# A change to a kernel

A Trainium2 kernel in raw Bass. Each change is traced through the code before it is run; then its result is given, and at the end why.

## The inputs

From the reference program:

~~~python
kernel_name = 'mk_adaln_attn_ffn_d1_seqx_r4_8f3e18'
~~~

The reference program's inputs, by name, type and shape:

~~~text
x: float32 [2, 1024, 256]
itok_Sx32_0_1023: int32 [1024, 32]
condB_uprev: float32 [2]
condB_tauraws: float32 [2]
cond_256: float32 [2, 64]
condB_bn2: float32 [2]
cond_1024: float32 [2, 256]
mask_SxS_bk0: bool [1024, 1024]
mask_Sx32_bk1: bool [1024, 32]
L0_cond_Wq: float32 [256, 256]
L0_cond_bq: float32 [256]
L0_cond_Wk: float32 [256, 256]
L0_cond_bk: float32 [256]
L0_cond_Wv: float32 [256, 256]
L0_cond_bv: float32 [256]
L0_cond_Wo: float32 [256, 256]
L0_cond_bo: float32 [256]
L0_attn_W_kqv: float32 [768, 256]
L0_attn_b_kqv: float32 [768]
L0_attn_W_proj: float32 [256, 256]
L0_attn_b_proj: float32 [256]
L0_cond2_tau_ctx: float32 []
L0_cond2_Wg: float32 [256, 512]
L0_cond2_bg: float32 [256]
L0_cond2_Wn1: float32 [64, 256]
L0_cond2_bn1: float32 [64]
L0_cond2_Wsoma: float32 [256, 256]
L0_cond2_bsoma: float32 [256]
L0_cond2_Wtemp: float32 [256, 256]
L0_cond2_btemp: float32 [256]
L0_cond2_Wout: float32 [256, 256]
L0_cond2_gamma: float32 [256]
L0_cond2_beta: float32 [256]
L0_ffn_router_w: float32 [8, 256]
L0_ffn_rg: float32 [8, 256, 1024]
L0_ffn_ru: float32 [8, 256, 1024]
L0_ffn_rd: float32 [8, 1024, 256]
L0_ffn_sg: float32 [256, 2048]
L0_ffn_su: float32 [256, 2048]
L0_ffn_sd: float32 [2048, 256]
~~~

## The kernel

This version passes the check below. Parts that the changes do not touch are left out, as marked.

~~~python
from contextlib import ExitStack
import concourse.bass as bass
from concourse import mybir
ALU = mybir.AluOpType
ACT = mybir.ActivationFunctionType
AX = mybir.AxisListType
F32 = mybir.dt.float32
BF16 = mybir.dt.bfloat16
U8 = mybir.dt.uint8
I32 = mybir.dt.int32
U32 = mybir.dt.uint32
P = 128
B, S, D, H = 2, 1024, 256, 16
DH = D // H
T = B * S
DC = D // P
NT = S // P
HALF = 512
NH = S // HALF
QUAD = 4
NQ = H // QUAD
# ... lines 22 to 25 left out
SPANS = P // K_SPARSE
SPAN = S // SPANS
# ... lines 28 to 30 left out
PARTS = 3
# ... lines 32 to 40 left out
I_R, I_S = 4 * D, 8 * D
CAP = max(int(1.25 * T / E), 1)
# ... lines 43 to 55 stand in the diff
CHUNKS = T // HALF
TPC = HALF // P
# ... lines 58 to 62 left out
CB = dict(ident=(0, P), neg_qk=(P, P), neg_kq=(2 * P, P), before=(3 * P, P), ones=(4 * P, P), iota=(5 * P, P))
CB_W = 6 * P
JOBS = [(att, b, q) for att, b in ((0, 0), (0, 1), (1, 0), (1, 1)) for q in range(NQ)]
class Signal:
    def __init__(self, handle, keys, step=1):
        self.handle, self.step = handle, step
        self.value = {k: (i + 1) * step for i, k in enumerate(keys)}
        self.total = len(self.value) * step
    def after(self, key):
        return self.handle, self.value[key]
    @property
    def end(self):
        return self.handle, self.total
class Psum:
# ... lines 77 to 80 left out
    def tile(self, key):
        return self.tiles[self.turn[key][0]]
    def filled(self, key):
        i, n = self.turn[key]
        return self.full[i], n + 1
    def emptied(self, key):
        i, n = self.turn[key]
        return self.empty[i], n + 1
# ... lines 89 to 93 left out
    def empty_sem(self, key):
        return self.empty[self.turn[key][0]]
class Waits:
    def __init__(self, engine):
        self.engine, self.known = engine, {}
    def wait_ge(self, mark):
        handle, value = mark
        if value > self.known.get(id(handle), 0):
# ... lines 102 to 113 stand in the diff
        if u[0] in BANKED:
            due = [(wait - 1, part) for wait, part in due]
# ... lines 116 to 122 stand in the diff
    return [("max", n, h, qt, half) for h in range(QUAD) for qt in range(NT) for half in range(NH)
            if not causal or half * HALF < (qt + 1) * P]
def max_width(u):
    _, n, _, qt, half = u
# ... lines 127 to 132 stand in the diff
    for u in items:
        out.append((lo + (hi - lo) * at / total, u))
        at += cost(u)
    return out
def cut(items, share, cost):
    total, at, k = sum(cost(u) for u in items), 0.0, 0
# ... lines 139 to 152 left out
def max_stream(n):
# ... lines 154 to 157 left out
    mine, after = of_job(n + 1), of_job(n + 2)
    if n:
        mine = cut(mine, 1 - LEAD, max_cost)[1]
    after = cut(after, 1 - LEAD, max_cost)[0]
    out = spread(mine, 0, LEAD, max_cost) if mine else []
    if n + 1 < len(JOBS):
        steps = finish(n + 1) + [None] + [("turn", n + 1)]
        out += [(LEAD + k / (QUAD * NT), u) for k, u in enumerate(steps) if u]
    return out + (spread(after, LEAD, 1, max_cost) if after else [])
def piece_units(n, kt):
# ... lines 168 to 187 stand in the diff
        if n + 2 < len(JOBS):
            plan.append(("stack", n + 2))
        values = [("v", att, b, kt) for kt in range(NT)] if q == 0 else []
        if (att, b, q) == (0, 1, 0):
            values.append(("w2load",))
        cost = [250 + S - first_of(att, u // QUAD) for u in range(QUAD * NT)]
        ends = [sum(cost[:u + 1]) / sum(cost) for u in range(QUAD * NT)]
# ... lines 195 to 202 stand in the diff
                plan += values[:2]
                values = values[2:]
# ... lines 205 to 226 stand in the diff
        plan.append(("o", n))
        if q % 2:
            extras += [("num", att, b, q // 2)] + GAP + [("inv", att, b, q // 2)] + GAP + [("times", att, b, q // 2)]
        if (att, b, q) == (1, 0, 0):
            plan.append(("mixload",))
        if (att, b, q) == (1, 0, 1):
# ... lines 233 to 240 stand in the diff
    plan = [("ctx", b)] + products("n1")
    for d in range(ND):
        plan += products("mod", d)
    for mc in range(DC):
# ... lines 245 to 247 left out
    for mc in range(DC):
        plan += products("soma", mc)
    for mc in range(DC):
# ... lines 251 to 258 left out
    plan = []
# ... lines 260 to 263 left out
        for _ in range(STEPS_PER_COLUMN):
# ... lines 265 to 268 left out
    plan = [("mixprep",)] + mix_plan(0)
# ... lines 270 to 298 left out
def build(nc, A, out):
    with ExitStack() as ctx:
        def sem(name):
            return ctx.enter_context(nc.semaphore(name))
        def signal(name, keys, step=1):
            return Signal(sem(name), keys, step)
        def sb(name, shape, dt=F32, scope=None):
            return (scope or ctx).enter_context(nc.sbuf_tensor("sb_" + name, shape, dt))
        def dram(name, shape, dt):
            return nc.dram_tensor(name, shape, dt, kind="Internal").ap()
# ... lines 309 to 311 left out
        count_d = dram("count_qk", [NT, P, S], BF16)
        countT_d = dram("count_kq", [NT, P, S], BF16)
# ... lines 314 to 320 left out
        def of(*kinds):
            return [u for u in PLAN if u[0] in kinds]
# ... lines 323 to 331 left out
                    keys += [("xT", u[1], c) for c in range(DC)]
            return keys
# ... lines 334 to 340 stand in the diff
        for u in TAIL:
            if u[0] == "down" and u[3] == 0:
                acc_keys.append(("acc", u[1], u[2]))
        BK = Psum(bank, [sem(f"bank_full{i}") for i in range(2)], [sem(f"bank_empty{i}") for i in range(2)], bank_uses())
        SC = Psum(wide[:2], [sem(f"wide_full{i}") for i in range(2)], [sem(f"wide_empty{i}") for i in range(2)],
# ... lines 346 to 350 left out
        C = {k: cb[:, a:a + n] for k, (a, n) in CB.items()}
        xT = sb("xT", [P, DC, T])
        weight = sb("weight", [P, NT, S])
# ... lines 354 to 382 left out
        def s1(name, shape, dt=F32):
            return sb(name, shape, dt, ph1)
        w_kqv = s1("w_kqv", [P, DC, 3 * D])
        wo = s1("w_o", [P, DC, D])
        bcol = s1("bias_cols", [P, 6, DC])
# ... lines 388 to 392 left out
        bias = s1("bias", [P, NT, S], BF16)
        prob = s1("prob", [P, N_PROB, S])
        v_aug = s1("v_aug", [P, NT, H, HB])
        o_raw = s1("o_raw", [P, 2, S])
        o_norm = s1("o_norm", [P, DC, S])
# ... lines 398 to 405 stand in the diff
        mrow = s1("mrow", [PARTS * QUAD, 1, S], BF16)
        idx_i = o_raw[:, 0, 0:SPAN].bitcast(I32)
        key_lo, key_hi = o_raw[:, 0, SPAN:2 * SPAN], o_raw[:, 0, 2 * SPAN:3 * SPAN]
# ... lines 409 to 411 left out
        fl = [flags[:, i, :] for i in range(10)]
        counts = prob[:, 0:4, :].rearrange("p a b -> p (a b)").bitcast(BF16).rearrange("p (k q) -> p k q", k=NT)
        hot_hi = bias[:].rearrange("p a b -> p (a b)").rearrange("p (t c) -> p t c", c=SPANS * NT)
        hots = [weight[:, 2 * i:2 * i + 2].rearrange("p a b -> p (a b)").bitcast(BF16)
# ... lines 416 to 430 stand in the diff
            (0, 1): [(o_norm[:, 1, k * HALF:(k + 1) * HALF], *late_parts[k]) for k in range(2)],
        }
        SPLIT[1, 0] = SPLIT[1, 1] = SPLIT[0, 1]
# ... lines 434 to 460 left out
        before = s2("before", [P, B * NT + 1, E], BF16)
# ... lines 462 to 479 left out
        expert_w = [w_slot(0), w_slot(1)]
        load = {k: signal(f"load_{k}", range(n), 16) for k, n in dict(
            cb=1, idx=3, cf=1, x0=1, x1=1, w1=1, w2=1, wo=1, small=3, mix=13, wproj=1, sg=1, su=1, sd=1).items()}
        zero_done = signal("zero_slots", range(4), 16)
        count_kq_done = signal("count_kq_stored", range(1), 16)
        count_qk_done = signal("count_qk_stored", range(NT), 16)
        parts_done = [signal(f"parts_store{k}", [(*u[1:], p) for u in of("third") if (u[4] * NH + u[5]) % 2 == k
                                                 for p in range(PARTS)], 16) for k in range(2)]
        stack_in = [signal(f"load_stack{k}", [(u[1], j) for u in of("stack") if u[1] % 3 == k
# ... lines 489 to 499 stand in the diff
        den_in = signal("load_den", [(*u, par) for u in PAIRS for par in range(2)], 16)
        inv_out = signal("store_inverse", PAIRS, 16)
# ... lines 502 to 505 left out
        pvdone = signal("pe_pv", of("pv"))
# ... lines 507 to 521 stand in the diff
        exp2_a = signal("act_exp", [u for u in of("score") if to_pool(*u[1:])])
        weigh_p = signal("pool_weigh", [u[1:] for u in of("score") if to_pool(*u[1:])])
        mix_d = signal("dve_mix", [u for u in of("gated", "inner", "temporal")])
# ... lines 525 to 554 left out
        for u in ATT:
            if u[0] == "score":
                prob_at[u[1:]] = len(prob_use)
                prob_use.append(("score", u[1], u[2] // QUAD))
        def prob_tile(key):
            return prob[:, prob_at[key] % N_PROB, :]
        def prob_vacant(key):
            i = prob_at[key] - N_PROB
            if i < 0:
                return [count_qk_done.end, count_kq_done.end, weight_d.after((0, NT - 1))] + parts_stored(0, 0)
            _, n, kt = prob_use[i]
            return [pvdone.after(LAST_OF_KT[n, kt])]
        OUTS = {(att, b): [u for u in of("resid" if att else "y") if u[1] == b] for att in range(2) for b in range(B)}
# ... lines 568 to 573 stand in the diff
        def parts_stored(att, b):
            return [parts_done[k].after((att, b, 1, DC - 1, k, PARTS - 1)) for k in range(2)]
# ... lines 576 to 588 left out
        def _(e):
# ... lines 590 to 604 left out
            for o in range(0, SLOTS, P * S * DC // D):
                n = min(P * S * DC // D, SLOTS - o)
                e.dma_start(slots_in[o:o + n, :].rearrange("(p k) n -> p (k n)", p=P),
                            zeros[:, 0:n * D // P]).then_inc(zero_done.handle, 16)
            e.dma_start(slots_out[SLOTS:SLOTS + 1, :], zeros[0:1, 0:D]).then_inc(zero_done.handle, 16)
            w.wait_ge(SC.emptied(COUNTED))
            e.dma_start(countT_d.rearrange("k p q -> p k q"), counts).then_inc(count_kq_done.handle, 16)
            for u in ATT:
                kind = u[0]
                if kind == "third":
# ... lines 615 to 622 stand in the diff
                    n = u[1]
                    att, b, q = JOBS[n]
                    i = n % 3
                    for mark in parts_stored(att, b):
                        w.wait_ge(mark)
# ... lines 628 to 638 left out
                    e.dma_start(stack_q[5 * DH:6 * DH, i].rearrange("d h t -> d (h t)"), one_part(0, 0, 1)).then_inc(sig, 16)
# ... lines 640 to 673 stand in the diff
                    for h in range(QUAD):
                        e.dma_start(stack_q[ROWS:ROWS_M, n % 3, h],
                                    mrow[h * PARTS:(h + 1) * PARTS, 0]).then_inc(mrow_done.handle, 16)
                elif kind == "o":
                    n = u[1]
                    if n >= 2:
                        was = PAIRS[n // 2 - 1]
                        w.wait_ge(num_in.after((*was, 1)))
# ... lines 682 to 684 left out
                elif kind == "num":
                    _, att, b, c = u
                    k = PAIRS.index(u[1:])
                    w.wait_ge(zero_done.end)
                    w.wait_ge(o_out.after(2 * k + 1))
                    if k:
                        w.wait_ge(inv_out.after(PAIRS[k - 1]))
# ... lines 692 to 698 stand in the diff
                        e.dma_start(o_norm[half_rows, c], src[:, 0:DH]).then_inc(num_in.handle, 16)
# ... lines 700 to 728 left out
            for u in TAIL:
# ... lines 730 to 739 left out
                elif kind == "fetch":
# ... lines 741 to 745 left out
                    rows = slots_in[x * CAP:(x + 1) * CAP, :]
# ... lines 747 to 749 left out
                elif kind == "eout":
                    x = u[1]
                    w.wait_ge(PV.emptied(("acc", "e", x)))
                    rows = slots_out[x * CAP:(x + 1) * CAP, :]
# ... lines 754 to 762 left out
        def _(e):
# ... lines 764 to 771 left out
            e.memset(o_norm[:], 0.0).then_inc(zeroed.handle, 1)
            w.wait_ge(zeroed.end)
            w.wait_ge(load["small"].end)
            for att in range(2):
                if att:
                    w.wait_ge(scaled.after("b0"))
                e.tensor_scalar(bcol[:, 2 * att], bcol[:, 2 * att], SCALE, None, ALU.mult).then_inc(scaled.handle, 1)
            w.wait_ge(scaled.after("b1"))
# ... lines 780 to 786 stand in the diff
                elif u[0] == "times":
                    w.wait_ge(num_in.after((*u[1:], 1)))
                    w.wait_ge(inv_in.after(u[1:]))
                    e.tensor_tensor(o_norm[:, u[3]], o_norm[:, u[3]], inv_b, ALU.mult).then_inc(times_p.handle, 1)
                elif u in exp2_a.value:
                    n, kt = u[1], u[2] // QUAD
# ... lines 793 to 822 left out
        def _(e):
# ... lines 824 to 831 left out
            for g in range(GROUPS):
                w.wait_ge(SC.filled(("count", g)))
                e.activation(counts.rearrange("p k (s t) -> p s k t", s=SPANS)[:, :, :, g * GROUP:(g + 1) * GROUP],
                             SC.tile(("count", g))[:].rearrange("p (t s k) -> p s k t", s=SPANS, k=NT),
                             ACT.Copy).then_inc(SC.empty_sem(("count", g)), 1)
            for u in ATT:
                kind = u[0]
                if kind == "product":
                    _, att, b, qk, mc, h = u
                    k = PRODUCTS[att, b].index(u)
                    done_k = parts_done[chain_set(u)]
                    w.wait_ge(scaled.after("b1"))
# ... lines 844 to 862 stand in the diff
                    top, rem, rem2 = (mneg[:, i] for i in range(3))
                    part = mpart[:, n % 2, :, :, k // 2].rearrange("p n h -> p h n")
                    if n >= 2:
                        w.wait_ge(BK.filled(("turn", n - 2)))
# ... lines 867 to 902 stand in the diff
                    first = first_of(JOBS[n][0], v // QUAD)
                    sc, p = SC.tile(u), prob_tile(u[1:])
                    w.wait_ge(SC.filled(u))
# ... lines 906 to 908 left out
                    for mark in prob_vacant(u[1:]):
                        w.wait_ge(mark)
# ... lines 911 to 932 left out
                elif kind == "y":
                    _, b, mc, half = u
# ... lines 935 to 940 left out
                    e.activation(y1[:, mc, half * HALF:(half + 1) * HALF], BK.tile(u)[:], ACT.Identity,
                                 bias=bcol[:, 4, mc:mc + 1]).then_inc(BK.empty_sem(u), 1)
            def act_out(u, dst, fn, bias_):
                h = u[-1]
                w.wait_ge(BK.filled(u))
                e.activation(dst[:, h * HALF:(h + 1) * HALF], BK.tile(u)[0:dst.shape[0]], fn,
                             bias=bias_).then_inc(BK.empty_sem(u), 1)
# ... lines 948 to 1022 left out
        def _(e):
            w = Waits(e)
            w.wait_ge(flag_a.after("exp_u"))
            sf = flag_d.handle
            e.tensor_scalar(fl[2], fl[1], LAMBDA_MAX, None, ALU.mult).then_inc(sf, 1)
            w.wait_ge(flag_d.after("lam"))
            e.tensor_scalar(fl[3], fl[2], SPARSE_THRESHOLD, None, ALU.is_ge).then_inc(sf, 1)
            w.wait_ge(flag_d.after("sparse"))
            e.tensor_scalar(fl[4], fl[3], -1.0, 1.0, ALU.mult, ALU.add).then_inc(sf, 1)
# ... lines 1032 to 1041 stand in the diff
            e.tensor_tensor(fl[9], fl[4], fl[8], ALU.subtract).then_inc(sf, 1)
            si = index_d.handle
            w.wait_ge(load["idx"].end)
            e.tensor_copy(key, idx_i).then_inc(si, 1)
            w.wait_ge(index_d.after("copy"))
            e.tensor_scalar(wrap, key, 0.0, float(S), ALU.is_lt, ALU.mult).then_inc(si, 1)
            w.wait_ge(index_d.after("neg"))
# ... lines 1049 to 1070 left out
            for g in range(GROUPS):
                ts = slice(g * GROUP, (g + 1) * GROUP)
                e.tensor_tensor(hot_hi[:, ts], spans[:].unsqueeze(1).broadcast_to([P, GROUP, SPANS * NT]),
                                hi16[:, ts].unsqueeze(2).broadcast_to([P, GROUP, SPANS * NT]),
                                ALU.is_equal).then_inc(hot_d.handle, 1)
                if g >= len(hots):
                    w.wait_ge(SC.filled(("count", g - len(hots))))
                e.tensor_tensor(hots[g % len(hots)], C["iota"].unsqueeze(1).broadcast_to([P, GROUP, P]),
                                lo16[:, ts].unsqueeze(2).broadcast_to([P, GROUP, P]),
# ... lines 1080 to 1101 stand in the diff
                    n = JOBS.index((att, b, 0))
                    if n:
                        w.wait_ge(pvdone.after(LAST_PV[n - 1]))
                    w.wait_ge(BK.filled(u))
                    e.tensor_tensor(v_aug[:, kt, :, 0:DH], BK.tile(u)[:, 0:D].rearrange("p (h d) -> p h d", h=H),
                                    bv[:, att, :].rearrange("p (h d) -> p h d", h=H),
                                    ALU.add).then_inc(BK.empty_sem(u), 1)
                elif kind == "max":
                    _, n, h, qt, half = u
                    att, b, q = JOBS[n]
                    lo, hi = half * HALF, min((half + 1) * HALF, (qt + 1) * P if att else S)
                    acc = rowmax[:, n % 2, h, qt, half:half + 1]
                    w.wait_ge(const_done.end)
                    if n >= 2:
                        w.wait_ge(top_d.after(("fin", n - 2, 0)))
                    w.wait_ge(BK.filled(u))
# ... lines 1118 to 1126 stand in the diff
                    top, rem, rem2 = (mneg[:, i] for i in range(3))
                    part = [mpart[:, n % 2, :, :, i].rearrange("p n h -> p h n") for i in range(2)]
                    st = top_d.handle
                    if k == 0:
                        for mark in [BK.emptied(v) for v in MAXES[n][-2:]]:
                            w.wait_ge(mark)
# ... lines 1133 to 1140 left out
                    elif k == 2:
                        w.wait_ge(top_a.after(("fin", n, 1)))
                        e.scalar_tensor_tensor(out=rem, in0=top, scalar=-1.0, in1=part[0], op0=ALU.mult,
                                               op1=ALU.subtract).then_inc(st, 1)
                    else:
                        w.wait_ge(top_a.after(("fin", n, 3)))
# ... lines 1147 to 1173 stand in the diff
                    p = prob_tile((n, v))
                    key_ = ("score", n, v)
                    w.wait_ge(exp_a.after(key_))
                    w.wait_ge(weight_d.after((JOBS[n][1], v // QUAD)))
                    for mark in prob_vacant((n, v)):
                        w.wait_ge(mark)
# ... lines 1180 to 1184 left out
                elif kind == "resid":
                    _, b, mc, half = u
# ... lines 1187 to 1191 left out
            for u in TAIL:
# ... lines 1193 to 1226 left out
                elif kind == "gated":
                    _, b, mc = u
# ... lines 1229 to 1400 left out
        def _(e):
# ... lines 1402 to 1411 left out
            for u in ATT:
                kind = u[0]
                if kind == "product":
                    _, att, b, qk, mc, h = u
# ... lines 1416 to 1428 left out
                elif kind == "v":
                    _, att, b, kt = u
                    w.wait_ge(scaled.after(att))
                    if att:
                        src = [y1[:, c] for c in range(DC)]
                        for v in OUTS[0, b][-2:]:
                            w.wait_ge(BK.emptied(v))
                    else:
                        src = [xT[:, c, b * S:(b + 1) * S] for c in range(DC)]
                        w.wait_ge(load[f"x{b}"].end)
                    w.wait_ge(BK.vacant(u))
                    for c in range(DC):
# ... lines 1441 to 1452 stand in the diff
                    causal = JOBS[n][0]
                    lo, hi = half * HALF, min((half + 1) * HALF, (qt + 1) * P if causal else S)
# ... lines 1455 to 1472 left out
                elif kind == "score":
                    _, n, v = u
                    kt, g = divmod(v, QUAD)
                    causal = JOBS[n][0]
                    first = first_of(causal, kt)
# ... lines 1478 to 1481 left out
                    for half in range(NH):
                        lo, hi = max(half * HALF, first), (half + 1) * HALF
# ... lines 1484 to 1491 left out
                elif kind == "pv":
                    _, n, kt, lo, hi = u
# ... lines 1494 to 1504 left out
                elif kind in ("y", "resid"):
                    _, b, mc, half = u
# ... lines 1507 to 1706 left out
    A = {k: nc.dram_tensor(k, v.shape, mybir.dt.from_np(v.dtype), kind="ExternalInput").ap()
         for k, v in arrays.items()}
# ... lines 1709 to 1712 left out
~~~

## The check

Each version is built for the chip and then run in the instruction-level simulator with its race detector on. The run must end, and the outputs must be finite and agree with the reference within bounds. A version can fail by a data race, a semaphore race, a deadlock, NaN or inf, wrong values, a read of memory that it has not written, or a refusal by the build. The simulator fills memory that was never written with NaN and refuses most reads of bytes that still belong to an earlier tile.

## Change 1, to the kernel above

~~~diff
--- before.py
+++ after.py
@@ -43,13 +43,14 @@
 SLOTS = E * CAP
 TILES = [(0, P), (P, P), (2 * P, CAP - 2 * P)]
 PIECE = HALF
-PIECES_AT = (0, 1, 0, 1)
+PIECES_AT = (0, 0, 1, 1)
 LEAD = 0.6
 FIN_STEPS = 6
 STACK_LOADS = 6
 PAUSE = ("pause",)
-GAP = [PAUSE] * 5
-POOL_HEADS = (0, 2)
+GAP = [PAUSE] * 8
+POOL_HEADS = ((0, 2), (0, 1, 2))
+SPLIT_FIRST, SPLIT_AT = (1, 1, 1), (1, 4, 5)
 BANKED = ("product", "v", "max", "turn", "y", "resid")
 STEPS_PER_COLUMN = 2
 COLUMNS_S, COLUMNS_R = I_S // P, I_R // P
@@ -102,12 +103,13 @@
             self.known[id(handle)] = value
             self.engine.wait_ge(handle, value)
 def to_pool(n, u):
-    return JOBS[n][0] == 0 and u % QUAD in POOL_HEADS
+    kt, g = divmod(u, QUAD)
+    return JOBS[n][0] == 0 and g in POOL_HEADS[kt % 2]
 def first_of(att, kt):
     return kt * P if att else 0
 def projection(att, b):
     return [("product", att, b, qk, mc, h) for qk in range(2) for mc in range(DC) for h in range(NH)]
-def with_splits(plan):
+def with_splits(plan, at):
     out, due = [], []
     for u in plan:
         out.append(u)
@@ -116,7 +118,7 @@
             out += [part for wait, part in due if wait == 0]
             due = [(wait, part) for wait, part in due if wait]
         if u[0] == "product":
-            due += [(1, ("second", *u[1:])), (3, ("third", *u[1:]))]
+            due += [(wait, (part, *u[1:])) for wait, part in zip(at, ("second", "middle", "third"))]
     return out + [part for _, part in sorted(due, key=lambda z: z[0])]
 def maxima(n):
     causal = JOBS[n][0] == 1
@@ -127,6 +129,9 @@
     return min((half + 1) * HALF, (qt + 1) * P if JOBS[n][0] else S) - half * HALF
 def finish(n):
     return [("fin", n, k) for k in range(FIN_STEPS)]
+def halves(chains):
+    n = len(chains) // 2
+    return [[z for u in part for z in (u, PAUSE, PAUSE)] for part in (chains[:n], chains[n:])]
 def spread(items, lo, hi, cost):
     total = sum(cost(u) for u in items)
     at, out = 0.0, []
@@ -168,20 +173,21 @@
     first = first_of(JOBS[n][0], kt)
     return [("pv", n, kt, max(lo, first), lo + PIECE) for lo in range(0, S, PIECE) if first < lo + PIECE]
 def attention_plan():
-    first = with_splits(projection(0, 0))
+    first = with_splits(projection(0, 0), SPLIT_FIRST)
     plan = [("stack", 0)]
     steps = maxima(0)
     for t in range(NT):
-        plan += [("kb_load", 0, t), ("kb", 0, t), steps.pop(0), steps.pop(0)]
+        plan += [("turn_count", t), ("kb", 0, t), steps.pop(0), steps.pop(0)]
     plan.append(("stack", 1))
     made = 0
     for k, f in enumerate(steps):
         plan.append(f)
         if k % 6 == 5 and made < NT:
-            plan += [("kw_load", 0, made), ("kw", 0, made)]
+            plan += [("kw_load", 0, made), ("kw", 0, made), ("kw_sum", 0, made)]
             made += 1
     plan += finish(0) + [("turn", 0)]
-    extras = projection(0, 1)
+    extras, more = halves(projection(0, 1))
+    late = []
     for n, (att, b, q) in enumerate(JOBS):
         causal = att == 1
         next_weights = (att, b, q) == (0, 0, NQ - 1)
@@ -195,8 +201,8 @@
         steps = [(0.9 * k / len(extras), 0, k, f) for k, f in enumerate(extras)]
         steps += [(at, 1, k, f) for k, (at, f) in enumerate(max_stream(n))]
         steps = [(at, f) for at, _, _, f in sorted(steps)]
-        extras = []
-        waiting, fresh, late = [], None, None
+        extras, more = more, []
+        waiting, fresh = [], None
         for u in range(QUAD * NT + 1):
             kt, g = divmod(u, QUAD)
             if u:
@@ -205,22 +211,22 @@
             if g == 0:
                 plan += waiting
                 waiting = []
+            while steps and (u >= QUAD * NT or steps[0][0] < ends[u]):
+                plan.append(steps.pop(0)[1])
             if u < QUAD * NT:
                 plan.append(("score", n, u))
-            while steps and (u >= QUAD * NT or steps[0][0] < ends[u]):
-                plan.append(steps.pop(0)[1])
             if fresh is not None:
                 if not causal and not to_pool(n, fresh):
                     plan.append(("weigh", n, fresh))
                 if fresh % QUAD == QUAD - 1:
                     waiting += piece_units(n, fresh // QUAD)
                     if next_weights:
-                        late = fresh // QUAD
-                        plan.append(("kw_load", 1, late))
+                        t = fresh // QUAD
+                        late += [(n, u, ("kw_load", 1, t)), (n, u + 3, ("kw", 1, t)), (n, u + 5, ("kw_sum", 1, t))]
+                        late.sort()
             fresh = u if u < QUAD * NT else None
-            if late is not None and (g == 3 or u == QUAD * NT):
-                plan.append(("kw", 1, late))
-                late = None
+            while late and (n - late[0][0]) * QUAD * NT + u >= late[0][1]:
+                plan.append(late.pop(0)[2])
             k = PIECES_AT[g] if u < QUAD * NT else len(waiting)
             plan += waiting[:k]
             waiting = waiting[k:]
@@ -233,8 +239,11 @@
             plan.append(("woload",))
         if q == NQ - 1:
             outs = [("y" if att == 0 else "resid", b, mc, half) for mc in range(DC) for half in range(NH)]
-            extras += GAP + outs + (projection(1, b) if att == 0 else [])
-    return first + with_splits([u for u in plan + extras if u != PAUSE])
+            extras += GAP + outs
+            if att == 0:
+                one, more = halves(projection(1, b))
+                extras += one
+    return first + with_splits([u for u in plan + extras if u != PAUSE], SPLIT_AT)
 def mix_plan(b):
     def products(name, *key):
         return [(name, b, *key, h) for h in range(NH)]
@@ -334,7 +343,7 @@
         def score_uses():
             keys = [("count", g) for g in range(GROUPS)]
             for u in PLAN:
-                if u[0] in ("score", "gu") or (u[0] == "kb_load" and u[1] == 0):
+                if u[0] in ("score", "gu") or u[0] == "turn_count":
                     keys.append(u)
             return keys
         acc_keys = [("job", n) for n in range(len(JOBS))]
@@ -398,8 +407,8 @@
         y1 = s1("y_prior", [P, DC, S])
         den = s1("den", [P, S * 2 * QUAD // P])
         tab = s1("tables", [P, 2, S], BF16)
-        tab8 = s1("tables8", [P, 2, S], U8)
-        lo16, hi16 = (y1[:, i, 0:SPAN // 2].bitcast(BF16) for i in range(2))
+        junk = s1("junk", [P, 2, HALF], BF16)
+        lo16, hi16 = (y1[:, i, S - SPAN // 2:S].bitcast(BF16) for i in range(2))
         rowmax = s1("rowmax", [P, 2, QUAD, NT, 2])
         mneg = s1("mneg", [P, 3, QUAD, NT])
         mpart = s1("mpart", [P, 2, NT, QUAD, PARTS], BF16)
@@ -416,15 +425,15 @@
                 .rearrange("p (t r) -> p t r", r=P) for i in range(NT // 2)]
         one = v_aug[:, 0, 0, DH:DH + 1]
         count_row = [prob[:, 6, i * HALF:(i + 1) * HALF].bitcast(BF16) for i in range(2)]
-        spare = y1[:, 0, :]
-        tab_w = (spare[:, 0:HALF].bitcast(BF16), spare[:, HALF:HALF + S // 4].bitcast(U8))
+        listed_w = [y1[:, i, 0:HALF].bitcast(BF16) for i in range(2)]
+        prior_w = [y1[:, i, HALF:HALF + S // 4].bitcast(U8) for i in range(2)]
         inv_b = o_raw[:, 0, :]
         idle = [stack_q[:, 2].rearrange("p h t -> p (h t)"),
                 prob[:, 4:6].rearrange("p a t -> p (a t)").bitcast(BF16)]
         tabs = tab[:].rearrange("p a t -> p (a t)")
-        tabs8 = tab8[:].rearrange("p a t -> p (a t)").bitcast(BF16)
-        late_parts = [tuple(tabs[:, j * HALF:(j + 1) * HALF] for j in range(PARTS)),
-                      (tabs[:, 3 * HALF:4 * HALF], tabs8[:, 0:HALF], tabs8[:, HALF:2 * HALF])]
+        first = o_norm[:, 0].bitcast(BF16)
+        late_parts = [(first[:, 2 * k * HALF:(2 * k + 1) * HALF], first[:, (2 * k + 1) * HALF:(2 * k + 2) * HALF],
+                       tabs[:, k * HALF:(k + 1) * HALF]) for k in range(2)]
         SPLIT = {
             (0, 0): [(z[:, 0:2 * HALF].bitcast(F32), *(z[:, (2 + j) * HALF:(3 + j) * HALF] for j in range(PARTS)))
                      for z in idle],
@@ -489,11 +498,9 @@
                                             for j in range(STACK_LOADS)], 16)
                     for k in range(3)]
         mrow_done = signal("store_mrow", [(u[1], h) for u in of("turn") for h in range(QUAD)], 16)
-        tab_keys = [u for u in of("kb_load", "kw_load") if u[0] == "kb_load" or u[1] == 0]
-        TAB = {u: i % 2 for i, u in enumerate(tab_keys)}
-        tab_in = [signal(f"load_tables{k}", [(u, j) for u in tab_keys if TAB[u] == k for j in range(1 + (u[1] == 1))], 16)
-                  for k in range(2)]
-        tab_w_in = signal("load_weight_tables", [(u, j) for u in of("kw_load") if u[1] == 1 for j in range(2)], 16)
+        tab_in = [signal(f"load_tables{k}", [u for u in of("kb_load") if u[2] % 2 == k], 16) for k in range(2)]
+        prior_in = [signal(f"load_prior{k}", [u for u in of("kw_load") if u[2] % 2 == k], 16) for k in range(2)]
+        listed_in = [signal(f"load_listed{k}", [u for u in of("kw_load") if u[1] and u[2] % 2 == k], 16) for k in range(2)]
         PAIRS = [u[1:] for u in of("num")]
         o_out = signal("store_o", range(len(JOBS)), 16)
         num_in = signal("load_num", [(*u, par) for u in PAIRS for par in range(2)], 16)
@@ -507,15 +514,15 @@
         const_done = signal("pool_const", ["ones", 0, 1, 2, "rowmax"])
         zeroed = signal("pool_zero", ["slots"])
         flag_a = signal("act_flag", ["exp_u", "exp_lam"])
-        flag_d = signal("dve_flag", ["lam", "sparse", "dense", "neg", "cap", "lam_dense", "minus", "keep", "rest"])
+        flag_d = signal("dve_flag", ["lam", "sparse", "dense", "neg", "cap", "keep", "rest"])
         index_d = signal("dve_index", ["copy", "neg", "wrap", "clamp"] + list(range(1, NT)) +
                          ["lo", "listed", "far", "hi", "lo16", "hi16"])
         hot_d = signal("dve_onehot", [(g, k) for g in range(GROUPS) for k in ("hi", "lo")])
-        tables_a = signal("act_tables", of("kb", "kw"))
-        bias_d = signal("dve_bias", [(u[1], u[2], k) for u in of("kb") for k in ("unlisted", "sum")])
-        weight_d = signal("dve_weight", [u[1:] for u in of("kw")])
-        split_d = signal("dve_split", of("third"))
-        split_a = signal("act_split", of("product", "second"))
+        tables_a = signal("act_tables", of("kw"))
+        bias_d = signal("dve_bias", [u[1:] for u in of("kb")])
+        weight_d = signal("dve_weight", [u[1:] for u in of("kw_sum")])
+        split_p = signal("pool_split", of("second", "third"))
+        split_a = signal("act_split", of("middle"))
         top_d = signal("dve_top", [u for u in of("fin") if u[2] % 2 == 0])
         top_a = signal("act_top", [u for u in of("fin") if u[2] % 2])
         exp_a = signal("act_exp_wide", [u for u in of("score") if JOBS[u[1]][0] == 0 and not to_pool(*u[1:])])
@@ -568,6 +575,8 @@
         PRODUCTS = {(att, b): [u for u in of("product") if u[1:3] == (att, b)] for att in range(2) for b in range(B)}
         MAXES = {n: [u for u in of("max") if u[1] == n] for n in range(len(JOBS))}
         TOKS = of("tok")
+        IN_JUNK = {u: i for i, u in enumerate([u for u in of("max") if JOBS[u[1]][0] == 0])}
+        JUNKED = list(IN_JUNK)
         COUNTED = ("count", GROUPS - 1)
         def chain_set(u):
             return (u[4] * NH + u[5]) % 2
@@ -615,8 +624,8 @@
                     _, att, b, qk, mc, h = u
                     k = chain_set(u)
                     for part, buf in enumerate(SPLIT[att, b][k][1:]):
-                        w.wait_ge((split_a.after(("product", *u[1:])), split_a.after(("second", *u[1:])),
-                                   split_d.after(u))[part])
+                        w.wait_ge((BK.emptied(("product", *u[1:])), split_a.after(("middle", *u[1:])),
+                                   split_p.after(u))[part])
                         dst = parts[att, b, qk, part, :, mc * H // DC:(mc + 1) * H // DC, h * HALF:(h + 1) * HALF]
                         e.dma_start(dst.rearrange("d h t -> h d t"), buf).then_inc(parts_done[k].handle, 16)
                 elif kind == "stack":
@@ -640,34 +649,30 @@
                     e.dma_start(stack_k[0:3 * DH, i].rearrange("d h t -> d (h t)"), one_part(1, 0, 3)).then_inc(sig, 16)
                     e.dma_start(stack_k[3 * DH:5 * DH, i].rearrange("d h t -> d (h t)"), one_part(1, 1, 2)).then_inc(sig, 16)
                     e.dma_start(stack_k[5 * DH:6 * DH, i].rearrange("d h t -> d (h t)"), one_part(1, 2, 1)).then_inc(sig, 16)
-                elif kind in ("kb_load", "kw_load") and u in TAB:
+                elif kind == "turn_count":
+                    t = u[1]
+                    w.wait_ge(SC.emptied(u))
+                    e.dma_start(count_d[t], count_row[t % 2]).then_inc(count_qk_done.handle, 16)
+                elif kind == "kb_load":
                     _, b, t = u
-                    i = TAB[u]
-                    before_ = [v for v in tab_keys if TAB[v] == i]
-                    k = before_.index(u)
-                    if k:
-                        was = before_[k - 1]
-                        w.wait_ge(bias_d.after((was[1], was[2], "sum")) if was[0] == "kb_load"
-                                  else weight_d.after(was[1:]))
-                    if b:
-                        for mark in parts_stored(0, 1):
-                            w.wait_ge(mark)
-                    rows = slice(t * P, (t + 1) * P)
-                    e.dma_start(tab8[:, i, :], A["prior" if kind == "kb_load" else "priorT"].bitcast(U8)[rows, :]
-                                ).then_inc(tab_in[i].handle, 16)
-                    if b:
-                        w.wait_ge(count_qk_done.end)
-                        e.dma_start(tab[:, i, :], count_d[t]).then_inc(tab_in[i].handle, 16)
-                    elif kind == "kb_load":
-                        w.wait_ge(SC.emptied(u))
-                        e.dma_start(count_d[t], count_row[t % 2]).then_inc(count_qk_done.handle, 16)
+                    for mark in parts_stored(0, 1):
+                        w.wait_ge(mark)
+                    w.wait_ge(count_qk_done.end)
+                    if t >= 2:
+                        w.wait_ge(bias_d.after((b, t - 2)))
+                    e.dma_start(tab[:, t % 2, :], count_d[t]).then_inc(tab_in[t % 2].handle, 16)
                 elif kind == "kw_load":
                     _, b, t = u
-                    if t:
-                        w.wait_ge(weight_d.after((b, t - 1)))
-                    e.dma_start(tab_w[1], A["priorT"].bitcast(U8)[t * P:(t + 1) * P, :]).then_inc(tab_w_in.handle, 16)
-                    w.wait_ge(count_kq_done.end)
-                    e.dma_start(tab_w[0], countT_d[t]).then_inc(tab_w_in.handle, 16)
+                    w.wait_ge(hot_d.end)
+                    if t >= 2:
+                        w.wait_ge(weight_d.after((b, t - 2)))
+                    elif b:
+                        w.wait_ge(weight_d.after((0, NT - 2 + t)))
+                    e.dma_start(prior_w[t % 2], A["priorT"].bitcast(U8)[t * P:(t + 1) * P, :]
+                                ).then_inc(prior_in[t % 2].handle, 16)
+                    if b:
+                        w.wait_ge(count_kq_done.end)
+                        e.dma_start(listed_w[t % 2], countT_d[t]).then_inc(listed_in[t % 2].handle, 16)
                 elif kind == "turn":
                     n = u[1]
                     w.wait_ge(BK.emptied(u))
@@ -692,7 +697,7 @@
                     if k >= DC:
                         w.wait_ge(BK.filled(OUTS[PAIRS[k - DC][0:2]][-1]))
                     if c and (att, b) != (1, 1):
-                        w.wait_ge(split_d.after(("third", *PRODUCTS[((0, 1), (1, 0), (1, 1))[k // DC]][-1][1:])))
+                        w.wait_ge(split_p.after(("third", *PRODUCTS[((0, 1), (1, 0), (1, 1))[k // DC]][-1][1:])))
                     for par in range(2):
                         src = o_d[par].rearrange("(h r) t -> h r t", r=HB)
                         half_rows = slice(par * P // 2, (par + 1) * P // 2)
@@ -780,7 +785,15 @@
             w.wait_ge(load["w1"].end)
             e.tensor_scalar(w_kqv[:, :, 0:D], w_kqv[:, :, 0:D], SCALE, None, ALU.mult).then_inc(scaled.handle, 1)
             for u in ATT:
-                if u[0] == "w2load":
+                if u[0] == "second":
+                    val, hi, mid, lo = SPLIT[u[1], u[2]][chain_set(u)]
+                    w.wait_ge(BK.emptied(("product", *u[1:])))
+                    e.tensor_tensor(val, val, hi, ALU.subtract).then_inc(split_p.handle, 1)
+                elif u[0] == "third":
+                    val, hi, mid, lo = SPLIT[u[1], u[2]][chain_set(u)]
+                    w.wait_ge(split_a.after(("middle", *u[1:])))
+                    e.tensor_tensor(lo, val, mid, ALU.subtract).then_inc(split_p.handle, 1)
+                elif u[0] == "w2load":
                     w.wait_ge(load["w2"].end)
                     e.tensor_scalar(w_kqv[:, :, D:2 * D], w_kqv[:, :, D:2 * D], SCALE, None,
                                     ALU.mult).then_inc(scaled.handle, 1)
@@ -844,19 +857,22 @@
                     if k >= 2:
                         w.wait_ge(done_k.after((*PRODUCTS[att, b][k - 2][1:], PARTS - 1)))
                     elif (att, b) == (0, 1):
-                        w.wait_ge(bias_d.after((0, NT - 1, "sum")))
-                        w.wait_ge(weight_d.after((0, NT - 1)))
+                        w.wait_ge(zero_done.end)
                     elif (att, b) == (1, 0):
-                        w.wait_ge(bias_d.after((1, NT - 1, "sum")))
+                        w.wait_ge(bias_d.after((1, NT - 1)))
+                        w.wait_ge(BK.filled(OUTS[0, 0][-1]))
                     elif (att, b) == (1, 1):
                         w.wait_ge(done_k.after((1, 0, 1, DC - 1, chain_set(u), PARTS - 1)))
+                        w.wait_ge(BK.filled(OUTS[0, 1][-1]))
                     w.wait_ge(BK.filled(u))
-                    e.activation(SPLIT[att, b][chain_set(u)][1], BK.tile(u)[:], ACT.Identity,
-                                 bias=bcol[:, 2 * att + qk, mc:mc + 1]).then_inc(split_a.handle, 1)
-                elif kind == "second":
+                    val, hi, mid, lo = SPLIT[att, b][chain_set(u)]
+                    e.activation(val, BK.tile(u)[:], ACT.Identity, bias=bcol[:, 2 * att + qk, mc:mc + 1])
+                    e.activation(hi, BK.tile(u)[:], ACT.Identity,
+                                 bias=bcol[:, 2 * att + qk, mc:mc + 1]).then_inc(BK.empty_sem(u), 1)
+                elif kind == "middle":
                     _, att, b, *_ = u
                     val, hi, mid, lo = SPLIT[att, b][chain_set(u)]
-                    w.wait_ge(BK.emptied(("product", *u[1:])))
+                    w.wait_ge(split_p.after(("second", *u[1:])))
                     e.activation(mid, val, ACT.Copy).then_inc(split_a.handle, 1)
                 elif kind == "fin" and u[2] % 2:
                     _, n, k = u
@@ -867,36 +883,24 @@
                     w.wait_ge(top_d.after(("fin", n, k - 1)))
                     e.activation(part, (top, rem, rem2)[k // 2], ACT.Copy,
                                  scale=-1.0 if k == 1 else 1.0).then_inc(top_a.handle, 1)
-                elif kind == "kb_load" and u[1] == 0:
-                    t = u[2]
+                elif kind == "turn_count":
+                    t = u[1]
                     w.wait_ge(SC.filled(u))
                     if t >= 2:
                         w.wait_ge(count_qk_done.after(t - 2))
-                        w.wait_ge(bias_d.after((0, t - 2, "unlisted")))
+                        w.wait_ge(bias_d.after((0, t - 2)))
                     e.activation(count_row[t % 2], SC.tile(u)[:, 0:HALF].bitcast(BF16),
                                  ACT.Copy).then_inc(SC.empty_sem(u), 1)
-                elif kind == "kb":
-                    _, b, t = u
-                    i = TAB["kb_load", b, t]
-                    w.wait_ge(tab_in[i].after((("kb_load", b, t), 1 if b else 0)))
-                    w.wait_ge(flag_d.after("rest"))
-                    w.wait_ge(BK.emptied(MAXES[NQ - 1][-1]) if b else SC.filled(COUNTED))
-                    e.activation(bias[:, t, :], tab8[:, i, :], ACT.Identity, bias=fl[6][:, b:b + 1],
-                                 scale=fl[7][:, b:b + 1]).then_inc(tables_a.handle, 1)
                 elif kind == "kw":
                     _, b, t = u
+                    w.wait_ge(prior_in[t % 2].after(("kw_load", b, t)))
+                    w.wait_ge(flag_d.after("rest"))
                     if b:
-                        w.wait_ge(tab_w_in.after((("kw_load", b, t), 1)))
                         for v in range(QUAD * t, QUAD * (t + 1)):
                             w.wait_ge(unit_ready(NQ - 1, v))
-                        t8 = tab_w[1]
                     else:
-                        i = TAB["kw_load", b, t]
-                        w.wait_ge(tab_in[i].after((("kw_load", b, t), 0)))
                         w.wait_ge(SC.filled(COUNTED))
-                        t8 = tab8[:, i, :]
-                    w.wait_ge(flag_d.after("rest"))
-                    e.activation(weight[:, t, :], t8, ACT.Identity, bias=fl[8][:, b:b + 1],
+                    e.activation(weight[:, t, :], prior_w[t % 2], ACT.Identity, bias=fl[8][:, b:b + 1],
                                  scale=fl[9][:, b:b + 1]).then_inc(tables_a.handle, 1)
                 elif kind == "score":
                     _, n, v = u
@@ -1032,10 +1036,6 @@
             w.wait_ge(flag_d.after("dense"))
             e.tensor_scalar(fl[5], fl[3], NEG, None, ALU.mult).then_inc(sf, 1)
             e.tensor_scalar(fl[2], fl[2], SPARSE_THRESHOLD, None, ALU.min).then_inc(sf, 1)
-            w.wait_ge(flag_d.after("cap"))
-            e.tensor_tensor(fl[7], fl[2], fl[4], ALU.mult).then_inc(sf, 1)
-            w.wait_ge(flag_d.after("lam_dense"))
-            e.tensor_scalar(fl[6], fl[7], -1.0, None, ALU.mult).then_inc(sf, 1)
             w.wait_ge(flag_a.after("exp_lam"))
             e.tensor_tensor(fl[8], fl[1], fl[4], ALU.mult).then_inc(sf, 1)
             w.wait_ge(flag_d.after("keep"))
@@ -1080,22 +1080,7 @@
                                 ALU.is_equal).then_inc(hot_d.handle, 1)
             for u in ATT:
                 kind = u[0]
-                if kind == "second":
-                    _, att, b, qk, mc, h = u
-                    val, hi, mid, lo = SPLIT[att, b][chain_set(u)]
-                    made = ("product", *u[1:])
-                    if (att, b) == (0, 1):
-                        w.wait_ge(zero_done.end)
-                    elif att:
-                        w.wait_ge(BK.filled(OUTS[0, b][-1]))
-                    w.wait_ge(split_a.after(made))
-                    e.scalar_tensor_tensor(out=val, in0=BK.tile(made)[:], scalar=bcol[:, 2 * att + qk, mc:mc + 1], in1=hi,
-                                           op0=ALU.add, op1=ALU.subtract).then_inc(BK.empty_sem(made), 1)
-                elif kind == "third":
-                    val, hi, mid, lo = SPLIT[u[1], u[2]][chain_set(u)]
-                    w.wait_ge(split_a.after(("second", *u[1:])))
-                    e.tensor_tensor(lo, val, mid, ALU.subtract).then_inc(split_d.handle, 1)
-                elif kind == "v":
+                if kind == "v":
                     _, att, b, kt = u
                     w.wait_ge(const_done.end)
                     w.wait_ge(load["small"].end)
@@ -1118,9 +1103,12 @@
                     if att:
                         e.tensor_reduce(acc, BK.tile(u)[:, 0:hi - lo], AX.X, ALU.max).then_inc(BK.empty_sem(u), 1)
                     else:
-                        w.wait_ge(bias_d.after((b, qt, "sum")))
+                        w.wait_ge(bias_d.after((b, qt)))
+                        i = IN_JUNK[u]
+                        if i >= 2:
+                            w.wait_ge(BK.emptied(JUNKED[i - 2]))
                         e.tensor_tensor_reduce(
-                            out=BK.tile(u)[:], in0=BK.tile(u)[:], in1=bias[:, qt, lo:hi], scale=1.0, scalar=-3e38,
+                            out=junk[:, i % 2], in0=BK.tile(u)[:], in1=bias[:, qt, lo:hi], scale=1.0, scalar=-3e38,
                             op0=ALU.add, op1=ALU.max, accum_out=acc).then_inc(BK.empty_sem(u), 1)
                 elif kind == "fin" and u[2] % 2 == 0:
                     _, n, k = u
@@ -1147,27 +1135,22 @@
                         e.tensor_tensor(rem2, rem, part[1], ALU.subtract).then_inc(st, 1)
                 elif kind == "kb":
                     _, b, t = u
-                    i = TAB["kb_load", b, t]
-                    o, tmp = bias[:, t, :], tab[:, i, :]
                     if b:
-                        w.wait_ge(tab_in[i].after((("kb_load", b, t), 1)))
-                        n_in = tmp
+                        w.wait_ge(tab_in[t % 2].after(("kb_load", b, t)))
+                        w.wait_ge(BK.emptied(MAXES[NQ - 1][-1]))
                     else:
-                        w.wait_ge(SC.emptied(("kb_load", 0, t)))
-                        n_in = count_row[t % 2]
-                    e.tensor_scalar(tmp, n_in, 0.0, fl[5][:, b:b + 1], ALU.is_equal, ALU.mult).then_inc(bias_d.handle, 1)
-                    w.wait_ge(tables_a.after(u))
-                    w.wait_ge(bias_d.after((b, t, "unlisted")))
-                    e.tensor_tensor(o, o, tmp, ALU.add).then_inc(bias_d.handle, 1)
-                elif kind == "kw":
+                        w.wait_ge(SC.emptied(("turn_count", t)))
+                        w.wait_ge(SC.filled(COUNTED))
+                    e.tensor_scalar(bias[:, t, :], tab[:, t % 2, :] if b else count_row[t % 2], 0.0, fl[5][:, b:b + 1],
+                                    ALU.is_equal, ALU.mult).then_inc(bias_d.handle, 1)
+                elif kind == "kw_sum":
                     _, b, t = u
                     o = weight[:, t, :]
-                    w.wait_ge(tables_a.after(u))
-                    n_in = counts[:, t, :]
+                    w.wait_ge(tables_a.after(("kw", b, t)))
                     if b:
-                        w.wait_ge(tab_w_in.after((("kw_load", b, t), 1)))
-                        n_in = tab_w[0]
-                    e.scalar_tensor_tensor(out=o, in0=n_in, scalar=fl[3][:, b:b + 1], in1=o, op0=ALU.mult,
+                        w.wait_ge(listed_in[t % 2].after(("kw_load", b, t)))
+                    e.scalar_tensor_tensor(out=o, in0=listed_w[t % 2] if b else counts[:, t, :],
+                                           scalar=fl[3][:, b:b + 1], in1=o, op0=ALU.mult,
                                            op1=ALU.add).then_inc(weight_d.handle, 1)
                 elif kind == "weigh":
                     _, n, v = u
@@ -1441,12 +1424,12 @@
                         i = e.matmul(BK.tile(u)[:, 0:D], src[c][:, kt * P:(kt + 1) * P], w_kqv[:, c, 2 * D:3 * D],
                                      start=(c == 0), stop=(c == DC - 1))
                     i.then_inc(BK.full_sem(u), 1)
-                elif kind == "kb_load" and u[1] == 0:
+                elif kind == "turn_count":
                     turned = SC.tile(u)[:, 0:HALF].bitcast(BF16)
                     w.wait_ge(SC.emptied(COUNTED))
                     w.wait_ge(SC.vacant(u))
                     for kb in range(NT):
-                        i = e.transpose(turned[:, kb * P:(kb + 1) * P], counts[:, kb, u[2] * P:(u[2] + 1) * P], C["ident"])
+                        i = e.transpose(turned[:, kb * P:(kb + 1) * P], counts[:, kb, u[1] * P:(u[1] + 1) * P], C["ident"])
                     i.then_inc(SC.full_sem(u), 1)
                 elif kind == "max":
                     _, n, h, qt, half = u
~~~

### Trace

1. Hunks in order.
- Constants: `PIECES_AT`, `GAP`, `POOL_HEADS` per kt parity, `SPLIT_FIRST`, `SPLIT_AT`.
- `to_pool`, `with_splits`, `halves`: the split becomes second/middle/third, and projections are spread over two jobs.
- Plan: `turn_count`, `kw_sum`, steps placed before `score`, a `late` list for batch-1 weights.
- SBUF: `tab8` removed, `junk` added, `lo16/hi16` moved to the end of `y1` rows, `listed_w/prior_w` in `y1`, `late_parts` hi/mid in `o_norm[:, 0]`.
- Signals: `tab_in`, `prior_in`, `listed_in`, `split_p`, `split_a`; `bias_d` has one key per tile; `flag_d` loses two keys.
- Sync: new waits and loads. Pool: second/third. ACT: product writes val and hi, `kb` removed. DVE: split removed, max writes `junk`, `kb` is one instruction. PE: rename.

2. Does the bias keep its value? The old bias was `prior*fl[7] + fl[6] + (count==0)*fl[5]`, with fl[7] = min(lam, threshold)*dense and fl[6] = -fl[7]. The new bias is only the count term.
- The visible reader of `bias` is the max unit; `hot_hi` is only an alias.
- Removed term: (prior-1)*fl[7], which is 0 or negative, bounded by `SPARSE_THRESHOLD`, and 0 for a sparse batch.
- The row maximum is a shift that cancels between `num` and `den`. The new maximum is at most the threshold higher.
- The prior still enters through `weight` (fl[8], fl[9]). The PE score lines 1478–1491 are left out, so a second use of `bias` there is not shown.

3. `flag_d` counts. Increments in order: lam, sparse, dense, neg (fl[5]), cap (fl[2] min), keep (fl[8]), rest (fl[9]). That is 7, matching 7 keys, and `after("keep")` = 6 follows fl[8]. `kb` on DVE reads fl[5] as a pointer scalar, and the later wait on "keep" covers "neg" = 4.

4. Signal order. `bias_d` gets one increment per `kb` in ATT order. `weight_d` is keyed and incremented on `kw_sum`, `tables_a` on `kw`, `split_p` on second and third (both Pool, ATT order), `split_a` on middle. `BK.empty_sem(product)` gets one increment, now from ACT. The diff does not show where `kb_load` for batch 1 is planned; it keeps `u[1]==1`, and only those units remain in `of("kb_load")`.

5. Split arithmetic. ACT writes val = x+bias (fp32) and hi (bf16). Pool computes `val - hi`, ACT copies mid, Pool computes `lo = val - mid`. All Pool operands are SBUF, so the PSUM ban is not touched. Mixed fp32/bf16 `tensor_tensor` is new on Pool; the elementwise path computes in fp32, and only integer adds are named as special.

6. The val write has no increment of its own. Pool's `second` waits `BK.emptied(product)`, which fires on the hi activation issued after val. The Trainium skill, PSUM, states that the ScalarE queue is strict FIFO. Both instructions run on the same datapath and have equal length, so the later increment stands for both. They write different bytes and both only read the bank.

7. Split schedule, `SPLIT_FIRST` (1,1,1): after product k+1 come second, middle and third of k, then product k+2, which waits `done_k` of k's stores. No wait points forward.

8. `SPLIT_AT` (1,4,5): does product k+2 come before third(k) in ATT? ACT's product k+2 waits on stores that need middle(k), which runs on ACT too. So middle(k) must precede product k+2, which needs 4 banked units in between, product k+1 included. Third needs 5 only for Pool and Sync order, because ACT merely waits for it.
- Pauses: 4 products and 8 pauses make 12 extras, 0.075 apart, so products are 0.225 apart and k to k+2 spans 0.45.
- Job 0: the max stream holds the cut of job 1's maxima over 0–0.6 (64 units, uncut since `n` = 0), about 48 in 0.45.
- Causal job 1,0: 48 maxima per job, about 29 over 0.6, still well over 4.
- Job (0,1,0)→(1,0) projections: extras follow `GAP` lists and outs, are denser, and at about 40 entries are 0.0225 apart. Six entries span 0.135, about 8 maxima.
The second half begins in the next job at 0, while the first half ended near 0.85, and the `after` stream fills 0.6–1. The order holds.

9. Timing of `more`. Projection(0,1) finishes in job 1, and job 4's maxima begin in job 2 (`after = of_job(n+2)`). `("stack", 4)` is appended in job 2, and waits `parts_stored(0,1)`, whose thirds are planned in job 1 or early job 2.
- The last product sits at 0.9·9/12 = 0.675, so five banked units follow inside job 1.
- Projection(1,0) runs over jobs 4 and 5, with stack 8 in job 6.
- Projection(1,1) runs over jobs 8 and 9, with stack 12 in job 10.

10. `o_norm[:, 0]` as hi/mid. `num` for c=0 writes it, and the wait on `split_p` is guarded by `if c and ...`, so c=0 has no such wait.
- num(0,0,0) is an extra of job 2 and waits `o_out.after(1)`, stored after job 1. On the Sync queue the thirds of (0,1) are issued earlier, but their stores read hi/mid asynchronously.
- Stack 4 precedes the steps of job 2, judging by its place before `values`, and waits `parts_stored(0,1)`, key (…,1,DC-1,k,PARTS-1), the last store of each set. That closes it.
- num(0,1,0) in job 6 follows stack 8 and is closed likewise. num(1,0,0) in job 10 follows stack 12.
- First writes: ACT waits `zero_done.end` for (0,1), and `BK.filled(OUTS[0,b][-1])` for (1,b), after PE read `o_norm`. In job 8, y(0,1) precedes these products.

11. `y1` aliases. `lo16` lies within columns 768–1023 if SPAN ≤ 512; `prior_w` takes 512–767 and `listed_w` 0–511, all disjoint. Loads wait `hot_d.end`. Reuse at t waits `weight_d(b,t-2)`, which follows `tables_a`. For b=1, t=0,1 the waits are (0,6) and (0,7).
- Late units: t=7 is set at u=32 of job 3, so `kw` is due at job 4 u=3 and `kw_sum` at u=5.
- y(0,0) writes `y1` in job 4, after more than 15 extras, far later in plan order. Its waits stand in lines 935–940, which are left out.
- `weigh` for kt=7 waits `weight_d(1,7)` and comes later.

12. `junk`. Slot reuse waits `BK.emptied(JUNKED[i-2])`, an earlier DVE unit. Nothing reads it, and it is SBUF, so bf16 output is legal. Space: +2 KiB `junk`, −2 KiB `tab8`.

13. `tab`. lo now uses only `tabs[0:1024]`. `kb_load` waits `parts_stored(0,1)`, and product (1,0) waits `bias_d(1,7)`. `count_row` rewrites wait both readers, as the passing code did with the same two marks, and here `count_qk_done(t-2)` is a partial count.
- Store t-1 waits `SC.emptied(t-1)` and can be in flight while ACT waits for 16(t-1).
- The old store had the same issue condition plus a `bias_d` wait, so this exposure is not new, but it is not closed.

14. Weighing. No certain fault appears. The riskiest new accesses are the `num` write into `o_norm[:, 0]`, closed by the stack's `parts_stored` wait, and the val write without an increment, closed by ACT's FIFO order. The `y1` overwrite rests on lines left out. The forecast is a pass, with a data race as the likeliest failure.

Verdict before the run: it passes the check (chance of passing: 57 in 100).

### Result

The version failed with a semaphore race.

~~~text
SemaphoreRace: Activation (I-1605) waits for semaphore $125 count_qk_stored >= 16, which can be met by SP (I-126) (incremented it to 16) and also by SP (I-128) (incremented it to 32): on hardware the wait may pass after either.
~~~

## Trying a fix

Step 13 found this and left it open. At t=2 Activation waits for `count_qk_done.after(0)`, 16, on $125, while SP's stores 0 (I-126) and 1 (I-128) can both be in flight. Each store must follow the previous store's completion.

~~~diff
--- before.py
+++ after.py
@@ -653,4 +653,6 @@
                     t = u[1]
                     w.wait_ge(SC.emptied(u))
+                    if t:
+                        w.wait_ge(count_qk_done.after(t - 1))
                     e.dma_start(count_d[t], count_row[t % 2]).then_inc(count_qk_done.handle, 16)
                 elif kind == "kb_load":
~~~

Store t now increments only after all 16·t earlier increments have arrived, so Activation's wait for 16(t-1) has a single meaning. Sync waits only on a DMA it has already issued, so no cycle arises, and no semaphore or byte is added. The two-slot prior, listed and table loads already wait for consumers. What may remain hidden is the val write without an increment, the `SPLIT_AT` order, or `y1` reuse behind left-out lines. Chance of passing: 64 in 100.

The patched version passed the check.

The run confirms that this order closes the reported race; it was not run on a chip. The patch cures the fault but adds more order than needed: it gives up the overlap of neighbouring stores. "Each store must follow the previous store's completion" is too strong, since one semaphore per slot of `count_row` would also do. The patched run reported no other wait of this kind.

## Why change 1 failed

The Trainium skill, DMA: Bandwidth & Descriptors, says that a later DMA's engines can fill a shared count. Before the change, ACT's `kb` for t=1 waited on `tab_in` for a `tab8` load issued after store 0, whose increments land after each engine's earlier writes. That was likely the protection (not run).

A chip is exposed too: ACT could overwrite `count_row[0]` while store 0 still reads it, corrupting `count_d[0]`.

The trace in hindsight. Step 13 reached the wait, counted it correctly and then discounted it: "The old store had the same issue condition plus a `bias_d` wait, so this exposure is not new". It compared only the SP side and assumed that ACT's state at the wait was unchanged. For store 1 the claim of a `bias_d` wait is also false: the old code took that wait only under `if k:`, and k is 0 for t=1. The diff deletes ACT's `kb` block, with `w.wait_ge(tab_in[i].after((("kb_load", b, t), 1 if b else 0)))`, and also the `tab8` load that SP issued between consecutive stores. No step listed the waits that left with that block.

Step 14 then said "No certain fault appears", omitted a point that step 13 had left "not closed", and named a data race as likeliest, though the open point was a semaphore race.

The patched version keeps the `val` write without an increment and the `y1` aliases. The simulator accepted them, which settles nothing about the chip.

To carry over. When a change removes waits or transfers ahead of a wait for a partial count of a DMA semaphore shared by several transfers, list what was removed and check whether the waiting engine has lost what told it that the counted transfers were complete, while an increment that the wait does not count is ordered neither after the wait nor after the increments that it counts. An unchanged wait line is not proof that it is still safe.
